# A change to a kernel

A Trainium2 kernel in raw Bass. Each change is traced through the code before it is run; then its result is given, and at the end why.

## The inputs

From the reference program:

~~~python
kernel_name = 'mk_gnn_resnorm_d4_gnn_r16_14e615'
~~~

The reference program's inputs, by name, type and shape:

~~~text
x: float32 [3125, 128]
src: int32 [53125]
dst: int32 [53125]
edge_attr_64: float32 [53125, 64]
edge_type_4: int32 [53125]
edge_weight: float32 [53125]
node_type_3: int32 [3125]
L0_gnn_W_R: float32 [4, 256, 128]
L0_gnn_b_R: float32 [4, 128]
L0_gnn_W_Q: float32 [4, 128, 128]
L0_gnn_b_Q: float32 [4, 128]
L0_gnn_W_K: float32 [4, 128, 128]
L0_gnn_b_K: float32 [4, 128]
L0_gnn_W_V: float32 [4, 128, 128]
L0_gnn_b_V: float32 [4, 128]
L0_gnn_a_w: float32 [256, 1]
L0_gnn_a_b: float32 [1]
L1_gnn_W1: float32 [320, 128]
L1_gnn_b1: float32 [128]
L1_gnn_W2: float32 [128, 128]
L1_gnn_b2: float32 [128]
L1_gnn_Wn: float32 [128, 128]
L1_gnn_bn: float32 [128]
L1_gnn_gamma: float32 [128]
L1_gnn_beta: float32 [128]
L2_gnn_global_context: float32 [64]
L2_gnn_Wk: float32 [3, 128, 128]
L2_gnn_Wq: float32 [3, 128, 128]
L2_gnn_Wv: float32 [3, 128, 128]
L2_gnn_rel_att: float32 [8, 16, 16]
L2_gnn_rel_msg: float32 [8, 16, 16]
L2_gnn_rel_pri: float32 [8]
L2_gnn_Wa: float32 [3, 128, 128]
L2_gnn_skip: float32 [3]
L2_gnn_ln_g: float32 [128]
L2_gnn_ln_b: float32 [128]
L2_gnn_film_w: float32 [64, 256]
L2_gnn_film_b: float32 [256]
~~~

## The kernel

This version passes the check below. Parts that the changes do not touch are left out, as marked.

~~~python
from contextlib import ExitStack
import concourse.bass as bass
from concourse import mybir
from concourse.alu_op_type import AluOpType as ALU
ACT = mybir.ActivationFunctionType
AX = mybir.AxisListType
F32 = mybir.dt.float32
I32 = mybir.dt.int32
P = 128
N = 3125
D = 128
E = 53125
J = 4
GE = J * P
Q = -(-E // GE)
T = Q * J
R = 4
H, DH = 8, 16
NT = 3
REL = 64
CTX = 64
K4 = 4
NGRP = -(-(N + 1 + P) // GE)
NP = NGRP * GE
WIN = 32
# ... lines 26 to 28 left out
BUCKET = 64
NB = -(-(N + 1) // BUCKET)
U = 4
KN = 5
GN = KN * P
NG = -(-N // GN)
CH = 13
NCH = Q // CH
RING = 2 * CH
NODES = NG * GN
REACH = 64
NEAR = 16
NEAR_KEYS = NEAR * R
# ... lines 42 to 44 left out
READY = [E // N * GN * (g + 1) // GE + 1 for g in range(NG - 1)] + [Q - 1]
SAFE = [E // N * GN * (g + 1) // GE - 3 for g in range(NG - 1)] + [Q - 1]
def build(nc, x, src, dst, edge_attr_64, edge_type_4, edge_weight, node_type_3,
# ... lines 48 to 65 left out
    near_row = dram("group_offsets", [Q, GE])
# ... lines 67 to 72 left out
    def sb(name, shape, dt=F32):
        return top.enter_context(nc.sbuf_tensor(name, shape, dt))
    ident = sb("ident", [P, P])
# ... lines 76 to 82 left out
    through = sb("through", [H, Q + 2])
    wide = sb("wide", [1, 6], I32)
    lane = sb("lane", [P, P // WIN])
# ... lines 86 to 94 left out
    def lay_out(src_t, w_t, near_t, part_t):
        with ExitStack() as ctx:
            def tmp(name, shape, dt=F32):
                return ctx.enter_context(nc.sbuf_tensor(name, shape, dt))
            def sem(name):
                return ctx.enter_context(nc.semaphore(name))
# ... lines 101 to 276 left out
                    def turn(n, frm):
                        for j in range(J):
                            mm = pe.transpose(ps[n][:, j, :], frm[:, j * P:(j + 1) * P], ident[0:Q, 0:Q])
                        mm.then_inc(turned, 1)
# ... lines 281 to 306 left out
    def scope(ctx, tag, slots=2):
        taken = []
        def sem(name):
            taken.append(nc.alloc_semaphore(f"{tag}_{name}"))
            return taken[-1]
# ... lines 312 to 315 left out
        return (lambda name, shape, dt=F32: ctx.enter_context(nc.sbuf_tensor(f"{tag}_{name}", shape, dt)),
                lambda name, shape: ctx.enter_context(nc.psum_tensor(f"{tag}_{name}", shape, F32)),
# ... lines 318 to 357 left out
    def hold(eng, semaphore, count):
        if not (isinstance(count, int) and count <= 0):
            eng.wait_ge(semaphore, count)
    def node_rows(table, g):
        return table[g * GN:(g + 1) * GN, :].rearrange("(a k) f -> a (k f)", k=KN)
    def of_nodes(sums, g, k, step=1, r=0):
        first = (g * GN + k) * step + r
        return sums[:, first:first + (P - 1) * KN * step + 1:KN * step]
# ... lines 366 to 444 left out
                    def turn(g):
                        pe.wait_ge(x_in[g % 2], 16 * (g // 2 + 1))
                        hold(pe, xt_ready, g)
                        for k in range(KN):
                            mm = pe.transpose(ps_x[:, k, :], xg[:, g % 2, k, :], ident[:, :])
                        mm.then_inc(turned, 1)
                    def project(g):
                        pe.wait_ge(xt_ready, g + 1)
                        for k in range(KN):
                            at = KN * g + k
                            hold(pe, up_out, at - 1)
                            pe.matmul(ps_up[at % 2][:, :], xt[:, g % 2, k, :], w_up[:, :, :].rearrange("f r g -> f (r g)"), start=True, stop=True).then_inc(up_mm, 1)
                            hold(pe, low_out, at - 1)
                            pe.matmul(ps_low[at % 2][:, :], xt[:, g % 2, k, :], w_low[:, :, :].rearrange("f r g -> f (r g)"), start=True, stop=True).then_inc(low_mm, 1)
# ... lines 459 to 468 left out
                    def copy_x(g):
                        act.wait_ge(turned, g + 1)
                        hold(act, low_mm, KN * (g - 1))
                        act.copy(xt[:, g % 2, :, :], ps_x[:, 0:KN, :]).then_inc(xt_ready, 1)
# ... lines 473 to 521 left out
    def rel_layer(u_cols, agg, share, parts):
        with ExitStack() as ctx:
            tmp, psum, sem, pair = scope(ctx, "e0")
            GS, SLOTS, WS, KS, SS, AHEAD = 6, CH + 8, 3, 2, 2, CH + 8
            gathered = tmp("gathered", [P, GS, J, 2 * D])
            rel = tmp("rel", [P, SLOTS, J, D])
            keys, window = tmp("keys", [NEAR_KEYS, KS, GE]), tmp("window", [NEAR_KEYS, WS, J, D])
            spread = tmp("spread", [NEAR_KEYS, SS, GE])
# ... lines 530 to 539 left out
            ps_r = [psum(f"ps_r{s}", [P, J, D]) for s in range(3)]
            ps_a = [psum(f"ps_a{s}", [P, 512]) for s in range(2)]
# ... lines 542 to 558 left out
            ps_n = psum("ps_n", [P, 2, 512])
# ... lines 560 to 563 left out
            links_in, cleared, set_up = sem("links_in"), sem("cleared"), sem("set_up")
            ends_laid, ends_mm, ends_out, linked, step, j_exped, weights_mm, at_nodes, joint_mm, joint_out = (sem(n) for n in
                ("ends_laid", "ends_mm", "ends_out", "linked", "step", "j_exped", "weights_mm", "at_nodes", "joint_mm", "joint_out"))
            weights_in, h_mm, negated, elu_exped, elu, with_x, stat, aggr, eps, rooted, flipped, normed = (sem(n) for n in
                ("weights_in", "h_mm", "negated", "elu_exped", "elu", "with_x", "stat", "aggr", "eps", "rooted", "flipped", "normed"))
            x_in = [sem(f"x_in{g}") for g in range(NG)]
            turned, xt_ready, tab_mm, rows_out, stored = (sem(n) for n in ("turned", "xt_ready", "tab_mm", "rows_out", "stored"))
            JOIN, PARTS, N_WEIGHTS = 15, 13, 3 + J
            pairs = [(0, 2), (2, 4), (4, KN)]
            flat = lambda a: a.rearrange("r q n -> r (q n)")
            spread_made, expanded, joined, shaped, scaled, reduced = (sem(n) for n in
# ... lines 575 to 577 left out
            node_marked, marked, distant, parted_keys, summed, added, shared, parted, tiles_told = (sem(n) for n in
# ... lines 579 to 642 left out
            def pe_program(pe, nw, early):
# ... lines 644 to 717 left out
                def turn(g):
                    pe.wait_ge(normed, g + 1)
                    for k in range(KN):
                        mm = pe.transpose(tiles_n[:, k, :], x_sb[:, g, k, :], ident[:, :])
                    mm.then_inc(turned, 1)
# ... lines 723 to 755 left out
            def act_program(act, nw, early):
# ... lines 757 to 764 left out
                def mark_nodes(p, w):
# ... lines 766 to 768 left out
                    for j in range(J):
                        far = act.activation(distance[:, j, 0:n], marked_by, ACT.Abs, bias=tile_part_t[:, p * J + j:p * J + j + 1], scale=-1.0)
# ... lines 771 to 811 left out
                def copy_x(g):
                    act.wait_ge(turned, g + 1)
                    act.wait_ge(elu, g + 1)
                    act.copy(xt[:, :, :], tiles_n).then_inc(xt_ready, 1)
                def table_rows(g, n):
                    a, b = pairs[n]
                    if n == 0:
                        hold(act, stored, 32 * g)
                    act.wait_ge(tab_mm, 3 * g + n + 1)
                    act.copy(rows[:, :, a:b, :].rearrange("p h k f -> p k h f"),
                             ps_n[:, n % 2, 0:(b - a) * 2 * D].rearrange("p (k h f) -> p k h f", h=2, f=D)).then_inc(rows_out, 1)
# ... lines 823 to 862 left out
            def dve_program(dve, nw, early):
# ... lines 864 to 875 left out
                def mark(p, w):
                    c, i = divmod(p, CH)
                    at = nw * p + w
                    hold(dve, summed, at - 1)
                    dve.wait_ge(node_marked, at + 1)
                    dve.wait_ge(attn_ready, c + 1)
                    dve.tensor_tensor(typed[:, at % 2, :, :, :], onehot[:, at % 2, :, :].unsqueeze(3).to_broadcast([P, J, TCOLS, R]),
                                      attn[:, c % 2, i, :, :].unsqueeze(2).to_broadcast([P, J, TCOLS, R]), ALU.mult).then_inc(marked, 1)
# ... lines 884 to 1001 left out
                def join_scale(g):
# ... lines 1003 to 1016 left out
                    for n in range(2):
                        a = n * (GN // 2)
                        hot = dve.tensor_scalar(at_node[:, a:a + GN // 2], iota[0:Q, 0:GN // 2], float(g * GN + a), first_s[:, 0:1], ALU.add, ALU.is_equal)
                    hot.then_inc(at_nodes, 1)
# ... lines 1021 to 1035 left out
                def add_all(p):
                    bases = window_bases([dve.engine], p)
                    for w in range(nw):
                        if nw > 1:
                            mark(p, w)
                        add(p, w, bases)
                dve.tensor_reduce(of_tile[:, :], ident[0:J * R, 0:J * R].rearrange("p (j r) -> p j r", r=R), AX.X, ALU.add).then_inc(tiles_told, 1)
                dve.wait_ge(tiles_told, 1)
                by_type = ident[0:CROWS, 0:CROWS].rearrange("p (r i) -> p r i", i=CH)
# ... lines 1045 to 1048 left out
                if nw > 1:
                    dve.memset(onehot[:, :, :, :], 0.0).then_inc(cleared, 1)
                    dve.wait_ge(cleared, 1)
                for t, g, part in turns(early):
                    c, late = divmod(t - 3, CH)
# ... lines 1054 to 1065 left out
                    if nw == 1 and 0 <= p + 1 < Q:
                        mark(p + 1, 0)
# ... lines 1068 to 1102 left out
                @block.vector
                def _(dve):
                    tiles_and_spread(dve, lambda nw, early: dve_program(dve, nw, early))
# ... lines 1106 to 1130 stand in the diff
            att, msg, pri = tmp("att", [P, H, DH]), tmp("msg", [P, H, DH]), tmp("pri", [P, H])
            zeros = tmp("zeros", [P, D])
            types, mask = tmp("types", [P, NG, KN], I32), tmp("mask", [P, NT, NG * KN])
            r1, y, z, v, y2 = (tmp(n, [P, 2, KN, D]) for n in ("r1", "y", "z", "v", "y2"))
            masked, xt = tmp("masked", [P, 2, KN, NT, D]), tmp("xt", [P, 2, NT, D])
            rows, q_rows = tmp("rows", [P, 2, KN, 2 * D]), tmp("q_rows", [P, 2, KN, D])
            stats, mean_var = tmp("stats", [P, 2, KN, 6]), tmp("mean_var", [P, 2, KN, 2])
# ... lines 1138 to 1144 stand in the diff
            stat2, aggr2, eps2, rooted2, flipped2, normed2, masked_made = (sem(n) for n in
                ("stat2", "aggr2", "eps2", "rooted2", "flipped2", "normed2", "masked_made"))
            x_turned, xt_ready, tab_mm, kv_out, q_out, pads_st = (sem(n) for n in ("x_turned", "xt_ready", "tab_mm", "kv_out", "q_out", "pads_st"))
            stored = pair("stored")
            below_made, shifted_down, by_edge_in = sem("below_made"), sem("shifted_down"), sem("by_edge_in")
            N_WEIGHTS = 9 + 2 * H
            wide_b = lambda a: a[:, :].unsqueeze(1).to_broadcast([P, KN, D])
# ... lines 1152 to 1161 stand in the diff
                    hold(pool, h_mm, q - GS + 1)
                    pool.nop(nofuse=True)
                    for j in range(J):
                        pool.indirect_dma_start(gathered[:, q % GS, j, :], None, msg_table,
                                                bass.IndirectOffsetOnAxis(ap=src_idx[:, q * J + j:q * J + j + 1], axis=0)).then_inc(src_in[q % GS], 16)
            def sync_program(sp, nw, early):
# ... lines 1168 to 1182 stand in the diff
                        sp.dma_start(lhs[0:REACH, at % WS, :], msg_window[bass.ds(base + w * REACH, REACH), :]).then_inc(win_in[at % WS], 16)
                def store(g):
                    s = g % 2
# ... lines 1186 to 1191 left out
                sp.wait_ge(cleared, 4)
                for s in range(WS):
                    sp.dma_start(lhs[REACH:REACH + REL, s, :], L1_gnn_W1[2 * D:, :]).then_inc(weights_in, 16)
                sp.dma_start(w2[:, :], L1_gnn_W2).then_inc(weights_in, 16)
                sp.dma_start(b1[:, :], L1_gnn_b1.rearrange("(f a) -> f a", a=1)).then_inc(weights_in, 16)
# ... lines 1197 to 1203 stand in the diff
                    if t < Q:
                        load(t)
                    if t == 2:
                        sp.dma_start(wn[:, :], L1_gnn_Wn).then_inc(node_weights_in, 16)
                        for to, frm in ((bn, L1_gnn_bn), (gamma, L1_gnn_gamma), (beta, L1_gnn_beta)):
# ... lines 1209 to 1218 left out
                for t in sorted(late):
                    store(late[t])
                sp.wait_ge(pads_st, 16 * 4)
# ... lines 1222 to 1267 stand in the diff
                    for n, w in enumerate((wk, wv)):
                        hold(pe, w_out, n)
                        for t in range(NT):
                            mm = pe.transpose(ps_x[:, t, :], w[:, t, :], ident[:, :])
                        mm.then_inc(w_mm, 1)
                    pe.wait_ge(w_out, 2)
                    pe.wait_ge(ready, 2)
                    for t in range(NT):
                        hold(pe, w_out, 2 + t)
                        pe.matmul(ps_r[:, 0:D], wkt[:, 0, t, :], att[:, :, :].rearrange("c h o -> c (h o)"), start=True, stop=True)
                        pe.matmul(ps_r[:, D:2 * D], wkt[:, 1, t, :], msg[:, :, :].rearrange("c h o -> c (h o)"), start=True, stop=True).then_inc(w_mm, 1)
# ... lines 1279 to 1286 stand in the diff
                    pe.wait_ge(masked_made, g + 1)
                    pe.wait_ge(w_out, 2 + NT)
                    hold(pe, xt_ready, at)
                    for t in range(NT):
                        mm = pe.transpose(ps_x[:, t, :], masked[:, g % 2, k, t, :], ident[:, :])
                    mm.then_inc(x_turned, 1)
                def project(at):
                    pe.wait_ge(xt_ready, at + 1)
                    hold(pe, q_out, at)
                    for t in range(NT):
                        mm = pe.matmul(ps_r[:, 0:C], xt[:, at % 2, t, :], w_all[:, t, :], start=(t == 0), stop=(t == NT - 1))
                    mm.then_inc(tab_mm, 1)
# ... lines 1299 to 1315 stand in the diff
                    if t == 6:
# ... lines 1317 to 1343 stand in the diff
                        act.copy(wkt[:, n, :, :], ps_x[:, 0:NT, :]).then_inc(w_out, 1)
                    act.wait_ge(node_weights_in, 16 * N_WEIGHTS)
                    for t in range(NT):
                        act.wait_ge(w_mm, 3 + t)
                        act.copy(w_all[:, t, 0:2 * D], ps_r[:, 0:2 * D]).then_inc(w_out, 1)
                def first_root(g):
                    act.wait_ge(eps, g + 1)
                    hold(act, flipped, g - 1)
                    act.activation(root[:, g % 2, :], var_eps[:, g % 2, :], ACT.Sqrt).then_inc(rooted, 1)
                def second_root(g):
                    act.wait_ge(eps2, g + 1)
                    hold(act, flipped2, g - 1)
                    act.activation(root2[:, g % 2, :], var_eps2[:, g % 2, :], ACT.Sqrt).then_inc(rooted2, 1)
                def copy_x(at):
                    act.wait_ge(x_turned, at + 1)
                    hold(act, tab_mm, at - 1)
                    act.copy(xt[:, at % 2, :, :], ps_x[:, 0:NT, :]).then_inc(xt_ready, 1)
                def table_rows(at):
                    g, k = divmod(at, KN)
                    if k == 0:
                        hold(act, stored[g % 2], 32 * (g // 2))
                    act.wait_ge(tab_mm, at + 1)
                    act.copy(rows[:, g % 2, k, :], ps_r[:, 0:2 * D]).then_inc(kv_out, 1)
# ... lines 1367 to 1407 stand in the diff
                        at = nw * q + w
# ... lines 1409 to 1415 stand in the diff
                                      accum_out=below[:, n:n + 1]).then_inc(below_made, 1)
                def weights():
                    dve.wait_ge(node_weights_in, 16 * N_WEIGHTS)
                    dve.tensor_scalar(pri[:, :], pri[:, :], DH ** -0.5, None, ALU.mult).then_inc(ready, 1)
                    for t in range(NT):
                        dve.tensor_scalar(mask[:, t, :], types[:, :, :].rearrange("p g k -> p (g k)"), float(t), None, ALU.is_equal).then_inc(masks, 1)
                    dve.wait_ge(ready, 1)
                    dve.tensor_tensor(att[:, :, :], att[:, :, :], pri[:, :].unsqueeze(2).to_broadcast([P, H, DH]), ALU.mult).then_inc(ready, 1)
# ... lines 1424 to 1432 stand in the diff
                                                 op0=ALU.max, op1=ALU.add).then_inc(summed, 1)
                        dve.wait_ge(summed, g + 1)
                        stats_of(dve, y[:, s, :, :], stats[:, s, :, :], mean_var[:, s, :, :], var_eps[:, s, :], stat, aggr, eps, g + 1)
                def norm(g):
# ... lines 1437 to 1445 left out
                    dve.tensor_tensor(r1[:, s, :, :], z[:, s, :, :], wide_b(gamma), ALU.mult).then_inc(scaled, 1)
                    dve.wait_ge(scaled, 2 * g + 2)
                    dve.tensor_tensor(y2[:, s, :, :], r1[:, s, :, :], v[:, s, :, :], ALU.add).then_inc(again, 1)
                    dve.wait_ge(again, g + 1)
                    stats_of(dve, y2[:, s, :, :], stats2[:, s, :, :], mean_var2[:, s, :, :], var_eps2[:, s, :], stat2, aggr2, eps2, g + 1)
                def norm_again(g):
# ... lines 1452 to 1460 left out
                    for k in range(KN):
                        for t in range(NT):
                            mk = dve.tensor_scalar(masked[:, s, k, t, :], x_sb[:, g, k, :], mask[:, t, g * KN + k:g * KN + k + 1], None, ALU.mult)
                    mk.then_inc(masked_made, 1)
                dve.memset(agg1[:, :], 0.0).then_inc(cleared, 1)
                dve.memset(att[:, :, :], 0.0).then_inc(cleared, 1)
                dve.memset(msg[:, :, :], 0.0).then_inc(cleared, 1)
                dve.memset(zeros[:, :], 0.0).then_inc(cleared, 1)
                dve.tensor_scalar(steps_down[:, :], iota[:, :], -1.0, None, ALU.mult).then_inc(cleared, 1)
                dve.tensor_scalar(bounds[:, :], iota[:, 0:NB], float(BUCKET), None, ALU.mult).then_inc(cleared, 1)
                dve.wait_ge(cleared, 6)
# ... lines 1472 to 1488 stand in the diff
                    if t == 6:
                        weights()
# ... lines 1491 to 1494 left out
                        dve.tensor_copy(bucket[:, :], bucket_i[:, :]).then_inc(shifted_down, 1)
                    if t in range(FIRST_BOUND, FIRST_BOUND + NB):
# ... lines 1497 to 1507 stand in the diff
                def _(pool):
                    pool_program(pool)
# ... lines 1510 to 1521 left out
    def head_and_rows(agg2, parts, below, bucket, first_bucket, bucket_base):
        with ExitStack() as ctx:
            tmp, psum, sem, pair = scope(ctx, "e2")
            ROWS = CH * H
            RING, WS = 24, 3
            SIZES = [CH] * NCH
            PARTS = len(SIZES)
            AT = [sum(SIZES[:c]) for c in range(PARTS + 1)]
            SOFT_AT = [AT[c + 1] for c in range(PARTS)]
            NODE_STEPS = 17
            chunk_of = [(c, i) for c in range(PARTS) for i in range(SIZES[c])]
            kv = tmp("kv", [P, RING, J, 2 * D])
            offsets, window = tmp("offsets", [P, WS, GE]), tmp("window", [P, WS, D])
            spread = tmp("spread", [P, 2, GE])
# ... lines 1536 to 1543 left out
            onehot, weighted = tmp("onehot", [P, 2, J, REACH + 2]), tmp("weighted", [P, 2, J, D])
# ... lines 1545 to 1551 left out
            wa = tmp("wa", [P, NT, D])
            gain, own, shift = tmp("gain", [P, D]), tmp("own", [P, D]), tmp("shift", [P, D])
            context = tmp("context", [CTX, 1])
            skip, alpha = tmp("skip", [P, NT]), tmp("alpha", [P, NT])
            types, mask = tmp("types", [P, NG, KN], I32), tmp("mask", [P, NT, NG * KN])
# ... lines 1557 to 1562 left out
            TU, RS, PIECE = 2 * J, 6, 4
            minus_after, renew = tmp("minus_after", [P, P]), tmp("renew", [P, NB, TU])
            inside, tally = tmp("inside", [P, 2, NB, TU]), tmp("tally", [P, 2, NB, TU])
            carry, picked = tmp("carry", [P, 2, NB]), tmp("picked", [P, NB, TU])
# ... lines 1567 to 1582 left out
            ps_a = [psum(f"ps_a{s}", [P, 512]) for s in range(2)]
# ... lines 1584 to 1587 left out
            ps_n = [psum(f"ps_n{s}", [P, 512]) for s in range(2)]
            cleared, set_up = sem("cleared"), sem("set_up")
            win_in, offsets_in, src_in, sent = pair("win_in", WS), pair("offsets_in", WS), pair("src_in", RING), pair("sent", RING)
            own_stored = pair("own_stored", NG)
            prepared, bucketed, scanned, carried, counted, chosen, ranked, placed, tagged, starts_mm, starts_out, based = (sem(n) for n in
                ("prepared", "bucketed", "scanned", "carried", "counted", "chosen", "ranked", "placed", "tagged", "starts_mm", "starts_out", "based"))
            SAID, BASES = 4, 4 * (Q // PIECE)
            links_in = sem("links_in")
            distant, spread_made, expanded, taken, reduced, weighed, marked, marked_far, summed, parted, added = (sem(n) for n in
                ("distant", "spread_made", "expanded", "taken", "reduced", "weighed", "marked", "marked_far", "summed", "parted", "added"))
            apart_made = sem("apart_made")
            rows_turned, soft, exped, back_turned, attn_ready, ends_laid, ends_mm, ends_out = (sem(n) for n in
# ... lines 1600 to 1602 left out
            weights_in, pre, sig, film_mm, h_mm, kept, blended, stat, aggr, eps, rooted, flipped, shaped = (sem(n) for n in
# ... lines 1604 to 1606 left out
            SOFT, JOIN, N_WEIGHTS, SET_UP = 9, 16, 8, 4
# ... lines 1608 to 1719 left out
            def pe_program(pe, nw, gw, early):
# ... lines 1721 to 1814 left out
                for t, ps, g, part in turns(early):
# ... lines 1816 to 1827 left out
                    turn = count_of(t, early)
# ... lines 1829 to 1844 left out
            def act_program(act, nw, gw, early):
# ... lines 1846 to 1855 left out
                def mark(p):
                    hold(act, summed, nw * (p - 1))
                    for j in range(J):
                        far = act.activation(onehot[:, p % 2, j, :], marks[:, :], ACT.Abs, bias=part_t[:, p * J + j:p * J + j + 1], scale=-1.0)
                    far.then_inc(apart_made, 1)
                    act.wait_ge(apart_made, p + 1)
                    act.activation(onehot[:, p % 2, :, :], onehot[:, p % 2, :, :], ACT.Relu, bias=1.0, scale=-1.0).then_inc(marked, 1)
# ... lines 1863 to 1877 left out
                def first_root(g):
                    act.wait_ge(eps, g + 1)
                    hold(act, flipped, g)
                    act.activation(root[:, :], var_eps[:, :], ACT.Sqrt).then_inc(rooted, 1)
                def second_root(g):
                    act.wait_ge(eps2, g + 1)
                    hold(act, flipped2, g)
                    act.activation(root2[:, :], var_eps2[:, :], ACT.Sqrt).then_inc(rooted2, 1)
# ... lines 1886 to 1913 left out
            def dve_program(dve, nw, gw, early):
# ... lines 1915 to 1921 left out
                def mark(u):
# ... lines 1923 to 1946 left out
                def base_piece(b):
                    n, side = divmod(b, 2)
# ... lines 1949 to 2069 left out
                def join_shares(g):
# ... lines 2071 to 2087 left out
                    for n in range(2):
                        a = n * (GN // 2)
                        hot = dve.tensor_scalar(at_node[:, a:a + GN // 2], iota[0:Q, 0:GN // 2], float(g * GN + a), first_s[:, 0:1], ALU.add, ALU.is_equal)
# ... lines 2091 to 2192 left out
                for t, ps, g, part in turns(early):
# ... lines 2194 to 2200 left out
                    turn = count_of(t, early)
# ... lines 2202 to 2249 left out
                    turn = count_of(t - 1, early)
# ... lines 2251 to 2268 left out
    def last_nodes(first_bucket, bucket_base):
        with ExitStack() as ctx:
            tmp, psum, sem, pair = scope(ctx, "n3")
            RS, HS, SIDE = 3, 4, 2 * BUCKET
            PER = 4
# ... lines 2274 to 2277 left out
            bias, y, z = (tmp(n, [P, 2, KN, D]) for n in ("bias", "y", "z"))
            stats, mean_var = tmp("stats", [P, 2, KN, 6]), tmp("mean_var", [P, 2, KN, 2])
            var_eps, root, inverse = (tmp(n, [P, 2, KN]) for n in ("var_eps", "root", "inverse"))
            ps_a = [psum(f"ps_a{s}", [P, SIDE]) for s in range(2)]
            ps_n = [psum(f"ps_n{s}", [P, 8, D]) for s in range(2)]
            rows_in = pair("rows_in", RS)
            cleared, moved, shifted, marked, distant, marked_a, summed, added, n_mm, own_made, mixed, stat, aggr, eps, rooted, flipped, normed = (sem(n) for n in
# ... lines 2285 to 2322 left out
            def pe_program(pe, nw, early):
# ... lines 2324 to 2335 left out
                def update(g):
                    pe.wait_ge(added, nw * (min(READY[g], Q - 1) + 1))
                    hold(pe, mixed, g - 1)
                    for k in range(KN):
                        mm = pe.matmul(ps_n[g % 2][:, k, :], of_nodes(sums, g, k), ident[:, :], start=True, stop=True)
                    mm.then_inc(n_mm, 1)
# ... lines 2342 to 2346 left out
            def act_program(act, nw, early):
                def mark(q):
                    by_s = marks_of(q, nw)[1]
                    c = q // PER
                    act.wait_ge(shifted, c + 1)
                    hold(act, marked_a, by_s)
                    for j in range(J):
                        far = act.activation(distance[:, j, :], iota[:, 0:SIDE], ACT.Abs, bias=apart[:, c % 2, q % PER, j:j + 1], scale=-1.0)
                    far.then_inc(distant, 1)
                    hold(act, summed, q - HS + 1)
                    act.wait_ge(distant, by_s + 1)
                    act.activation(onehot[:, q % HS, :, :], distance[:, :, :], ACT.Relu, bias=1.0, scale=-1.0).then_inc(marked_a, 1)
                def own(g):
                    hold(act, mixed, g - 1)
                    act.mul(bias[:, g % 2, :, :], x_sb[:, g, :, :], 1.25).then_inc(own_made, 1)
                def first_root(g):
                    act.wait_ge(eps, g + 1)
                    hold(act, flipped, g - 1)
                    act.activation(root[:, g % 2, :], var_eps[:, g % 2, :], ACT.Sqrt).then_inc(rooted, 1)
# ... lines 2366 to 2372 left out
            def dve_program(dve, nw, early):
# ... lines 2374 to 2378 left out
                def mark(q, w):
                    at = nw * q + w
                    c = q // PER
                    dve.wait_ge(shifted, c + 1)
                    hold(dve, summed, at - HS + 1)
                    dve.tensor_tensor(onehot[:, at % HS, :, :], iota[:, 0:SIDE].unsqueeze(1).to_broadcast([P, J, SIDE]),
                                      apart[:, c % 2, q % PER, :].unsqueeze(2).to_broadcast([P, J, SIDE]), ALU.is_equal).then_inc(marked, 1)
                def add(q, w, base):
                    at = nw * q + w
                    to = bass.ds(base + w * SIDE, SIDE)
                    dve.wait_ge(summed, at + 1)
                    hold(dve, added, at)
                    dve.tensor_tensor(sums[:, to], sums[:, to], ps_a[at % 2][:, :], ALU.add).then_inc(added, 1)
# ... lines 2392 to 2394 left out
                def mix(g):
# ... lines 2396 to 2398 left out
                    dve.scalar_tensor_tensor(out=y[:, s, :, :], in0=ps_n[s][:, 0:KN, :], scalar=0.75,
                                             in1=bias[:, s, :, :], op0=ALU.mult, op1=ALU.add).then_inc(mixed, 1)
                    dve.wait_ge(mixed, g + 1)
# ... lines 2402 to 2411 left out
                dve.memset(sums[:, :], 0.0).then_inc(cleared, 1)
                dve.wait_ge(cleared, 1)
                if nw == 1:
                    shift(0)
                    mark(0, 0)
                    mark(1, 0)
                for t, g, part in turns(early):
                    if nw > 1 and t < Q:
# ... lines 2420 to 2422 left out
                        for w in range(nw):
                            if w:
                                dve.wait_ge(marked, nw * t + w)
                                dve.tensor_scalar(apart[:, t // PER % 2, t % PER, :], apart[:, t // PER % 2, t % PER, :], float(SIDE), None, ALU.subtract).then_inc(moved, 1)
                                dve.wait_ge(moved, (nw - 1) * t + w)
                            mark(t, w)
                            add(t, w, base)
                    if nw == 1 and t + 2 < Q:
                        if (t + 2) % PER == 0:
                            shift((t + 2) // PER)
                        if not by_scalar(t + 2, nw):
                            mark(t + 2, 0)
# ... lines 2435 to 2453 left out
    with ExitStack() as layer0:
# ... lines 2455 to 2458 left out
        with ExitStack() as front:
            by_edge = [front.enter_context(nc.sbuf_tensor(f"first_{n}", [P, T], F32)) for n in ("src_t", "w_t", "minus_near_t", "part_t")]
# ... lines 2461 to 2463 left out
    src_t, w_t, near_t, part_t = (sb(n, [P, T]) for n in ("src_t", "w_t", "minus_near_t", "part_t"))
# ... lines 2465 to 2467 left out
    agg1 = layer1.enter_context(nc.sbuf_tensor("agg1", [P, NODES + GE], F32))
    messages(agg1, below, tile_part_t)
# ... lines 2470 to 2477 left out
def kernel(**inputs):
    import numpy as np
    import concourse.bacc as bacc
    from concourse.bass_utils import run_bass_kernel_spmd
# ... lines 2482 to 2488 stand in the diff
    build(nc, **args)
    result = run_bass_kernel_spmd(nc, [arrays], core_ids=[0])
    return result.results[0]["out_0_dram"]
~~~

## The check

Each version is built for the chip and then run in the instruction-level simulator with its race detector on. The run must end, and the outputs must be finite and agree with the reference within bounds. A version can fail by a data race, a semaphore race, a deadlock, NaN or inf, wrong values, a read of memory that it has not written, or a refusal by the build. The simulator fills memory that was never written with NaN and refuses most reads of bytes that still belong to an earlier tile. The race detector takes semaphore waits and drains, with what follows from them, as order. Queue order serves between TensorE's matmuls and transposes, except in the row-tile case below; on another engine it does not order a compute instruction's write after an earlier compute instruction's read, whatever the distance. It also counts as data races, when nothing orders them, two engines on one PSUM bank and 32-partition quadrant, reads included; two matmuls from different row tiles of one tiling mode into one bank and quadrant; and two Pool instructions in which different Q7 cores both read or both write the same 16 partitions, the cores being counted from each operand's start partition. A wait on an engine's compute instruction covers its earlier compute instructions. Most reads of SBUF or PSUM bytes last written under another tensor's name are refused, padding included.

## Change 1, to the kernel above

~~~diff
--- before.py
+++ after.py
@@ -1106,25 +1106,29 @@
     def messages(agg1, below, bucket):
         with ExitStack() as ctx:
             tmp, psum, sem, pair = scope(ctx, "e1")
-            GS, WS, HS = 6, 4, 6
+            GS, WS, HS, KS, AS, MS = 8, 4, 8, 3, 3, 3
             C = 3 * D
             PASSES = GE // REACH
             FIRST_BOUND = 12
+            L_MARK, L_HIDE, L_SEND, L_BIAS, L_RELU, L_COLLECT, L_ADD = 2, 1, 2, 3, 3, 4, 5
+            UPDATE, FIRST_ROOT, NORM, SECOND_ROOT, AGAIN, TURN = (0, 2), 5, 6, 7, 8, 9
+            PARTS = TURN + 2 * (KN - 1) + 5
             w2 = tmp("w2", [P, D])
             b1, b2 = tmp("b1", [P, 1]), tmp("b2", [P, D])
             gathered = tmp("gathered", [P, GS, J, D])
-            mixed = tmp("mixed", [P, HS, J, REACH + REL])
+            picks = tmp("picks", [P, HS, J, REACH])
             bounds, lower, bucket_i = tmp("bounds", [P, NB]), tmp("lower", [P, 2, T]), tmp("bucket_i", [P, T], I32)
             hot, steps_down = tmp("hot", [P, PASSES - 1, J, REACH]), tmp("steps_down", [P, GE])
-            lhs, rhs = tmp("lhs", [P, WS, D]), tmp("rhs", [P, 2, GE])
-            hidden, shifted, message = (tmp(n, [P, 2, J, D]) for n in ("hidden", "shifted", "message"))
-            ps_t, ps_m, ps_a = psum("ps_t", [P, J, P]), psum("ps_m", [P, J, D]), psum("ps_a", [P, REACH])
-            ps_h = [psum(f"ps_h{s}", [P, J, D]) for s in range(2)]
+            lhs, rhs = tmp("lhs", [P, WS, D]), tmp("rhs", [P, HS, GE])
+            offsets, far = tmp("offsets", [REACH, KS, GE]), tmp("far", [REACH, GE])
+            hidden = tmp("hidden", [P, AS, J, D])
+            shifted, message = (tmp(n, [P, MS, J, D]) for n in ("shifted", "message"))
+            ps_h = [psum(f"ps_h{s}", [P, J, D]) for s in range(AS)]
+            ps_m = [psum(f"ps_m{s}", [P, J, D]) for s in range(MS)]
             weights_in, win_in, attr_in, src_in = sem("weights_in"), pair("win_in", WS), pair("attr_in", HS), pair("src_in", GS)
-            cleared, tail_in, marked, turned, copied, sides_mm, h_mm, h_out, m_mm, biased, m_out, a_mm, added = (sem(n) for n in
-                ("cleared", "tail_in", "marked", "turned", "copied", "sides_mm", "h_mm", "h_out", "m_mm", "biased", "m_out", "a_mm", "added"))
-            full = (E - (Q - 1) * GE) // P
-            rest = E - (Q - 1) * GE - full * P
+            near_in = pair("near_in", KS)
+            cleared, marked, spread_made, sides_mm, h_mm, h_out, m_mm, biased, m_out, a_mm, added = (sem(n) for n in
+                ("cleared", "marked", "spread_made", "sides_mm", "h_mm", "h_out", "m_mm", "biased", "m_out", "a_mm", "added"))
             wn, bn, gamma, beta = tmp("wn", [P, D]), tmp("bn", [P, D]), tmp("gamma", [P, D]), tmp("beta", [P, D])
             wk, wv, wkt = tmp("wk", [P, NT, D]), tmp("wv", [P, NT, D]), tmp("wkt", [P, 2, NT, D])
             w_all = tmp("w_all", [P, NT, C])
@@ -1138,7 +1142,8 @@
             var_eps, root, inverse = (tmp(n, [P, 2, KN]) for n in ("var_eps", "root", "inverse"))
             stats2, mean_var2 = tmp("stats2", [P, 2, KN, 6]), tmp("mean_var2", [P, 2, KN, 2])
             var_eps2, root2, inverse2 = (tmp(n, [P, 2, KN]) for n in ("var_eps2", "root2", "inverse2"))
-            ps_n, ps_x, ps_r = psum("ps_n", [P, K4, D]), psum("ps_x", [P, K4, D]), psum("ps_r", [P, 512])
+            ps_x, ps_r = psum("ps_x", [P, K4, D]), psum("ps_r", [P, 512])
+            ps_a = [ps_x[:, NT, n * REACH:(n + 1) * REACH] for n in range(2)] + [ps_r[:, C + n * REACH:C + (n + 1) * REACH] for n in range(2)]
             node_weights_in, ready, w_mm, w_out, masks, n_mm, n_out, summed, stat, aggr, eps, rooted, flipped, normed, scaled, again = (sem(n) for n in
                 ("node_weights_in", "ready", "w_mm", "w_out", "masks", "n_mm", "n_out", "summed", "stat", "aggr", "eps", "rooted", "flipped", "normed",
                  "scaled", "again"))
@@ -1152,10 +1157,10 @@
             def turns(early):
                 steps, at = {}, -1
                 for g in range(NG):
-                    at = max(READY[g] + 5 if early and g < NG - 1 else Q + 4, at + 1)
-                    for part in range(KN + 8):
+                    at = max(READY[g] + L_ADD + 1 if early and g < NG - 1 else Q + L_ADD, at + 1)
+                    for part in range(PARTS):
                         steps[at + part] = (g, part)
-                    at += KN + 7
+                    at += PARTS - 1
                 return [(t, *steps.get(t, (None, None))) for t in range(at + 1)]
             def pool_program(pool):
                 for q in range(Q):
@@ -1168,15 +1173,10 @@
                 def load(q):
                     base = group_base_of(sp.engine, q)
                     hold(sp, sides_mm, nw * (q - HS + 1))
-                    hold(sp, a_mm, nw * (q - HS + 1))
-                    s = q % HS
-                    if q < Q - 1:
-                        sp.dma_start(mixed[:, s, :, REACH:REACH + REL], edge_attr_64[q * GE:(q + 1) * GE, :].rearrange("(j p) f -> p j f", p=P)).then_inc(attr_in[s], 16)
-                    else:
-                        sp.dma_start(mixed[0:rest, s, full, REACH:REACH + REL], edge_attr_64[E - rest:E, :]).then_inc(tail_in, 16)
-                        sp.wait_ge(tail_in, 16)
-                        sp.dma_start(mixed[:, s, 0:full, REACH:REACH + REL],
-                                     edge_attr_64[q * GE:q * GE + full * P, :].rearrange("(j p) f -> p j f", p=P)).then_inc(attr_in[s], 16)
+                    hold(sp, spread_made, nw * (q - KS + 1))
+                    sp.dma_start(offsets[:, q % KS, :], near_row[q:q + 1, :].broadcast_to([REACH, GE])).then_inc(near_in[q % KS], 16)
+                    n = min(GE, E - q * GE)
+                    sp.dma_start(rhs[REACH:REACH + REL, q % HS, 0:n], edge_attr_64[:, q * GE:q * GE + n]).then_inc(attr_in[q % HS], 16)
                     for w in range(nw):
                         at = nw * q + w
                         hold(sp, sides_mm, at - WS + 1)
@@ -1197,7 +1197,7 @@
                 sp.dma_start(b2[:, :], across(L1_gnn_b2, D)).then_inc(weights_in, 16)
                 late = {}
                 for t, g, part in turns(early):
-                    if part == KN + 7:
+                    if part == PARTS - 1:
                         late[t + 5] = g
                     if t in late:
                         store(late.pop(t))
@@ -1222,46 +1222,35 @@
                 sp.wait_ge(stored[0], 32 * (-(-NG // 2)))
                 sp.wait_ge(stored[1], 32 * (NG // 2))
             def pe_program(pe, nw, early):
-                def sides(q):
-                    s, s2 = q % HS, q % 2
-                    pe.wait_ge(attr_in[s], 16 * (q // HS + 1))
-                    pe.wait_ge(marked, q + 1)
-                    hold(pe, h_out, q - 1)
-                    for w in range(nw):
-                        at = nw * q + w
-                        hold(pe, copied, at)
-                        for j in range(J):
-                            if w == 0:
-                                mm = pe.transpose(ps_t[:, j, :], mixed[:, s, j, :], ident[:, :])
-                            else:
-                                mm = pe.transpose(ps_t[0:REACH, j, :], hot[:, w - 1, j, :], ident[:, :])
-                        mm.then_inc(turned, 1)
-                        if nw > 1:
-                            first_layer(q, w)
                 def first_layer(q, w):
                     at = nw * q + w
-                    k = P if w == 0 else REACH
+                    k, side = (P, rhs[:, q % HS, :]) if w == 0 else (REACH, far[:, :])
+                    if w == 0:
+                        pe.wait_ge(attr_in[q % HS], 16 * (q // HS + 1))
+                        hold(pe, h_out, q - AS + 1)
                     pe.wait_ge(win_in[at % WS], 16 * (at // WS + 1))
-                    pe.wait_ge(copied, at + 1)
-                    pe.matmul(ps_h[q % 2][:, :, :], lhs[0:k, at % WS, :], rhs[0:k, at % 2, :], start=(w == 0), stop=False, skip_group_check=True).then_inc(sides_mm, 1)
+                    pe.wait_ge(spread_made, at + 1)
+                    pe.matmul(ps_h[q % AS][:, :, :], lhs[0:k, at % WS, :], side, start=(w == 0), stop=False, skip_group_check=True).then_inc(sides_mm, 1)
                 def own(q):
                     pe.wait_ge(src_in[q % GS], 16 * J * (q // GS + 1))
                     for j in range(J):
-                        mm = pe.matmul(ps_h[q % 2][:, j, :], gathered[:, q % GS, j, :], ident[:, :], start=False, stop=True, skip_group_check=True)
+                        mm = pe.matmul(ps_h[q % AS][:, j, :], gathered[:, q % GS, j, :], ident[:, :], start=False, stop=True, skip_group_check=True)
                     mm.then_inc(h_mm, 1)
                 def send(q):
                     pe.wait_ge(h_out, q + 1)
-                    hold(pe, biased, q)
+                    hold(pe, biased, q - MS + 1)
                     for j in range(J):
-                        mm = pe.matmul(ps_m[:, j, :], hidden[:, q % 2, j, :], w2[:, :], start=True, stop=True)
+                        mm = pe.matmul(ps_m[q % MS][:, j, :], hidden[:, q % AS, j, :], w2[:, :], start=True, stop=True)
                     mm.then_inc(m_mm, 1)
                 def collect(q):
                     pe.wait_ge(m_out, q + 1)
+                    pe.wait_ge(marked, q + 1)
                     for w in range(nw):
-                        hold(pe, added, nw * q + w)
+                        at = nw * q + w
+                        hold(pe, added, at - 3)
                         for j in range(J):
-                            picked = mixed[:, q % HS, j, 0:REACH] if w == 0 else hot[:, w - 1, j, :]
-                            mm = pe.matmul(ps_a[:, :], message[:, q % 2, j, :], picked, start=(j == 0), stop=(j == J - 1))
+                            picked = picks[:, q % HS, j, :] if w == 0 else hot[:, w - 1, j, :]
+                            mm = pe.matmul(ps_a[at % 4], message[:, q % MS, j, :], picked, start=(j == 0), stop=(j == J - 1))
                         mm.then_inc(a_mm, 1)
                 def weights():
                     pe.wait_ge(node_weights_in, 16 * N_WEIGHTS)
@@ -1279,8 +1268,11 @@
                 def update(g, half):
                     pe.wait_ge(added, nw * (min(READY[g], Q - 1) + 1))
                     hold(pe, n_out, 2 * g + half)
-                    for k in range(K4 * half, KN if half else K4):
-                        mm = pe.matmul(ps_n[:, k % K4, :], of_nodes(agg1, g, k), wn[:, :], start=True, stop=True)
+                    hold(pe, xt_ready, KN * g)
+                    if g == 0:
+                        pe.wait_ge(w_out, 2)
+                    for k in range(NT * half, KN if half else NT):
+                        mm = pe.matmul(ps_x[:, k % NT, :], of_nodes(agg1, g, k), wn[:, :], start=True, stop=True)
                     mm.then_inc(n_mm, 1)
                 def turn(at):
                     g, k = divmod(at, KN)
@@ -1299,17 +1291,16 @@
                 pe.wait_ge(weights_in, 16 * (WS + 3))
                 for t, g, part in turns(early):
                     if nw == 1:
-                        if 0 <= t - 1 < Q:
-                            first_layer(t - 1, 0)
-                            own(t - 1)
                         if t < Q:
-                            sides(t)
-                        if 0 <= t - 2 < Q:
-                            send(t - 2)
-                        if 0 <= t - 3 < Q:
-                            collect(t - 3)
+                            first_layer(t, 0)
+                            own(t)
+                        if 0 <= t - L_SEND < Q:
+                            send(t - L_SEND)
+                        if 0 <= t - L_COLLECT < Q:
+                            collect(t - L_COLLECT)
                     elif t < Q:
-                        sides(t)
+                        for w in range(nw):
+                            first_layer(t, w)
                         own(t)
                         send(t)
                         collect(t)
@@ -1317,27 +1308,22 @@
                         weights()
                     if g is None:
                         continue
-                    if part < 2:
-                        update(g, part)
-                    if 6 <= part < KN + 6:
-                        turn(KN * g + part - 6)
-                    if 7 <= part < KN + 7:
-                        project(KN * g + part - 7)
+                    if part in UPDATE:
+                        update(g, UPDATE.index(part))
+                    k, odd = divmod(part - TURN, 2)
+                    if odd == 0 and 1 <= k <= KN:
+                        project(KN * g + k - 1)
+                    if odd == 0 and 0 <= k < KN:
+                        turn(KN * g + k)
             def act_program(act, nw, early):
-                def copy(q, w):
-                    at = nw * q + w
-                    k = P if w == 0 else REACH
-                    act.wait_ge(turned, at + 1)
-                    hold(act, sides_mm, at - 1)
-                    act.copy(rhs[0:k, at % 2, :], ps_t[0:k, :, :].rearrange("k j e -> k (j e)")).then_inc(copied, 1)
                 def hide(q):
                     act.wait_ge(h_mm, q + 1)
-                    hold(act, m_mm, q - 1)
-                    act.activation(hidden[:, q % 2, :, :], ps_h[q % 2][:, :, :], ACT.Relu, bias=b1[:, 0:1]).then_inc(h_out, 1)
+                    hold(act, m_mm, q - AS + 1)
+                    act.activation(hidden[:, q % AS, :, :], ps_h[q % AS][:, :, :], ACT.Relu, bias=b1[:, 0:1]).then_inc(h_out, 1)
                 def send(q):
                     act.wait_ge(biased, q + 1)
-                    hold(act, a_mm, nw * (q - 1))
-                    act.activation(message[:, q % 2, :, :], shifted[:, q % 2, :, :], ACT.Relu).then_inc(m_out, 1)
+                    hold(act, a_mm, nw * (q - MS + 1))
+                    act.activation(message[:, q % MS, :, :], shifted[:, q % MS, :, :], ACT.Relu).then_inc(m_out, 1)
                 def weights():
                     for n in range(2):
                         act.wait_ge(w_mm, n + 1)
@@ -1367,41 +1353,44 @@
                     act.copy(q_rows[:, g % 2, k, :], ps_r[:, 2 * D:C]).then_inc(q_out, 1)
                 act.wait_ge(weights_in, 16 * (WS + 3))
                 for t, g, part in turns(early):
-                    if g is not None:
-                        if part == 2:
-                            first_root(g)
-                        if part == 4:
-                            second_root(g)
-                        if 8 <= part:
-                            table_rows(KN * g + part - 8)
-                        if 7 <= part < KN + 7:
-                            copy_x(KN * g + part - 7)
                     if nw == 1:
-                        if 0 <= t - 1 < Q:
-                            hide(t - 1)
-                        if t < Q:
-                            copy(t, 0)
-                        if 0 <= t - 2 < Q:
-                            send(t - 2)
+                        if 0 <= t - L_HIDE < Q:
+                            hide(t - L_HIDE)
+                        if 0 <= t - L_RELU < Q:
+                            send(t - L_RELU)
                     elif t < Q:
-                        for w in range(nw):
-                            copy(t, w)
                         hide(t)
                         send(t)
                     if t == 6:
                         weights()
+                    if g is None:
+                        continue
+                    if part == FIRST_ROOT:
+                        first_root(g)
+                    if part == SECOND_ROOT:
+                        second_root(g)
+                    k, odd = divmod(part - TURN, 2)
+                    if odd == 0 and 2 <= k < KN + 2:
+                        table_rows(KN * g + k - 2)
+                    if odd == 0 and 1 <= k <= KN:
+                        copy_x(KN * g + k - 1)
             def dve_program(dve, nw, early):
+                def spread(q, w):
+                    at = nw * q + w
+                    side = rhs[0:REACH, q % HS, :] if w == 0 else far[:, :]
+                    dve.wait_ge(near_in[q % KS], 16 * (q // KS + 1))
+                    hold(dve, sides_mm, at if w else nw * (q - HS + 1))
+                    dve.tensor_scalar(side, offsets[:, q % KS, :], -float(w * REACH), lane[0:REACH, 0:1], ALU.add, ALU.is_equal).then_inc(spread_made, 1)
                 def mark(q):
                     hold(dve, a_mm, nw * (q - (HS if nw == 1 else 1) + 1))
-                    hold(dve, turned, nw * (q - HS + 1))
                     near = near_t[:, q * J:(q + 1) * J].unsqueeze(2).to_broadcast([P, J, REACH])
                     for w in range(1, nw):
                         dve.tensor_tensor(hot[:, w - 1, :, :], steps_down[:, w * REACH:(w + 1) * REACH].unsqueeze(1).to_broadcast([P, J, REACH]), near, ALU.is_equal)
-                    dve.tensor_tensor(mixed[:, q % HS, :, 0:REACH], steps_down[:, 0:REACH].unsqueeze(1).to_broadcast([P, J, REACH]), near, ALU.is_equal).then_inc(marked, 1)
+                    dve.tensor_tensor(picks[:, q % HS, :, :], steps_down[:, 0:REACH].unsqueeze(1).to_broadcast([P, J, REACH]), near, ALU.is_equal).then_inc(marked, 1)
                 def bias(q):
                     dve.wait_ge(m_mm, q + 1)
-                    hold(dve, m_out, q - 1)
-                    dve.tensor_tensor(shifted[:, q % 2, :, :], ps_m[:, :, :], b2[:, :].unsqueeze(1).to_broadcast([P, J, D]), ALU.add).then_inc(biased, 1)
+                    hold(dve, m_out, q - MS + 1)
+                    dve.tensor_tensor(shifted[:, q % MS, :, :], ps_m[q % MS][:, :, :], b2[:, :].unsqueeze(1).to_broadcast([P, J, D]), ALU.add).then_inc(biased, 1)
                 def add(q):
                     base = group_base_of(dve.engine, q)
                     for w in range(nw):
@@ -1409,7 +1398,7 @@
                         to = bass.ds(base + w * REACH, REACH)
                         dve.wait_ge(a_mm, at + 1)
                         hold(dve, added, at)
-                        dve.tensor_tensor(agg1[:, to], agg1[:, to], ps_a[:, :], ALU.add).then_inc(added, 1)
+                        dve.tensor_tensor(agg1[:, to], agg1[:, to], ps_a[at % 4], ALU.add).then_inc(added, 1)
                 def count(n):
                     hold(dve, below_made, n - 1)
                     dve.tensor_scalar(lower[:, n % 2, :], src_t[:, :], float(BUCKET * n), 0.0, ALU.is_lt, ALU.add,
@@ -1424,9 +1413,9 @@
                     dve.wait_ge(masks, NT)
                 def update(g, half):
                     s = g % 2
-                    a, b = (K4, KN) if half else (0, K4)
+                    a, b = (NT, KN) if half else (0, NT)
                     dve.wait_ge(n_mm, 2 * g + half + 1)
-                    dve.tensor_tensor(r1[:, s, a:b, :], ps_n[:, 0:b - a, :], bn[:, :].unsqueeze(1).to_broadcast([P, b - a, D]), ALU.add).then_inc(n_out, 1)
+                    dve.tensor_tensor(r1[:, s, a:b, :], ps_x[:, 0:b - a, :], bn[:, :].unsqueeze(1).to_broadcast([P, b - a, D]), ALU.add).then_inc(n_out, 1)
                     if half:
                         dve.wait_ge(n_out, 2 * g + 2)
                         dve.scalar_tensor_tensor(out=y[:, s, :, :], in0=r1[:, s, :, :], scalar=0.0, in1=x_sb[:, g, :, :],
@@ -1472,17 +1461,22 @@
                 dve.wait_ge(weights_in, 16 * (WS + 3))
                 dve.wait_ge(by_edge_in, 16 * 4)
                 if nw == 1:
-                    mark(0)
-                    mark(1)
+                    for q in range(L_MARK):
+                        spread(q, 0)
+                        mark(q)
                 for t, g, part in turns(early):
                     if nw == 1:
-                        if t + 2 < Q:
-                            mark(t + 2)
-                        if 0 <= t - 4 < Q:
-                            add(t - 4)
-                        if 0 <= t - 2 < Q:
-                            bias(t - 2)
+                        if t + L_MARK < Q:
+                            spread(t + L_MARK, 0)
+                        if 0 <= t - L_BIAS < Q:
+                            bias(t - L_BIAS)
+                        if t + L_MARK < Q:
+                            mark(t + L_MARK)
+                        if 0 <= t - L_ADD < Q:
+                            add(t - L_ADD)
                     elif t < Q:
+                        for w in range(nw):
+                            spread(t, w)
                         mark(t)
                         bias(t)
                         add(t)
@@ -1497,11 +1491,11 @@
                         count(t - FIRST_BOUND)
                     if g is None:
                         continue
-                    if part < 2:
-                        update(g, part)
-                    if part == 3:
+                    if part - 2 in UPDATE:
+                        update(g, UPDATE.index(part - 2))
+                    if part == NORM:
                         norm(g)
-                    if part == 5:
+                    if part == AGAIN:
                         norm_again(g)
             with nc.Block() as block:
                 @block.gpsimd
@@ -2482,7 +2476,7 @@
     nc = bacc.Bacc("TRN2", target_bir_lowering=False, num_devices=1)
     arrays, args = {}, {}
     for name, value in inputs.items():
-        a = np.ascontiguousarray(value)
+        a = np.ascontiguousarray(np.asarray(value).T if name == "edge_attr_64" else value)
         arrays[f"in_{name}_dram"] = a
         args[name] = nc.dram_tensor(f"in_{name}_dram", a.shape, mybir.dt.from_np(a.dtype), kind="ExternalInput").ap()
     args["out"] = nc.dram_tensor("out_0_dram", OUT[0], mybir.dt.from_np(np.dtype(OUT[1])), kind="ExternalOutput").ap()
~~~

### Trace

1. The hunks, in order:
   - Constants: GS 6→8, HS 6→8, new KS, AS, MS = 3, lags L_*, the UPDATE..TURN schedule, PARTS = 9+8+5 = 22.
   - Buffers: `mixed` becomes `picks`; `rhs` has HS slots; `offsets` and `far` are new; `hidden` has AS slots, `shifted` and `message` have MS.
   - PSUM: `ps_t`, `ps_n` and the separate `ps_a` go. `ps_h` and `ps_m` have three tensors each. `ps_a` becomes four slices of `ps_x` and `ps_r`.
   - Semaphores: `near_in` and `spread_made` are new; `tail_in`, `turned`, `copied` go.
   - `load`: brings `near_row` and a transposed `edge_attr_64` straight into `rhs`.
   - PE: `sides` goes; `first_layer`, `own`, `send`, `collect`, `update` are re-slotted.
   - ACT: `copy` goes. DVE: `spread` is added, `mark`, `bias`, `add` and `update` change.
   - Host: `edge_attr_64` is transposed.

2. Sizes. N = 3125, E = 53125, GE = 512, so Q = 104 and the last group has 53125 − 103·512 = 389 edges. GN = 640, NG = 5.
   PSUM: `ps_h` takes 3 banks ([P, 4, 128] fp32 = 2 KiB), `ps_m` 3, `ps_x` 1, `ps_r` 1, which is 8 of 8. It fits exactly.
   SBUF change: `picks` −4096, `gathered` +4096, `rhs` +12288, `offsets` +6144, `far` +2048, `hidden` +2048, `shifted` and `message` +4096, giving about 26 KiB of growth. The full total depends on allocations that are left out, so it cannot be formed.

3. Is `rhs` written in full before it is read? Rows 0:64 are written by `spread` on DVE, announced by `spread_made`. Rows 64:128 come by `rhs[REACH:REACH + REL, q % HS, 0:n]`, announced by `attr_in`. At q = 103, slot 7, n = 389: columns 389..511 keep what q = 95 put there. They are written, finite bytes of the same tensor, and the old tail likewise left old rows in `mixed` for padded edges. Closed by q = 7, 15, ..., 95 having filled that slot.

4. Can a refill overtake a reader? `load(8)` has `hold(sp, sides_mm, nw * (q - HS + 1))` = 1, so group 0's first layer is done. `offsets` at q = 3 waits for `spread_made` ≥ 1, and `spread(3)` waits for `near_in[0]` ≥ 32. `spread(8)` holds `sides_mm` ≥ 1. These slots hold.
   The sign and origin of `near_row` and `lane[0:REACH, 0:1]` are set in lines left out; `mark` uses `steps_down` = −iota against `minus_near_t`, which is consistent with a positive offset in `near_row`.

5. Could the new lags deadlock? For nw = 1, at t = 5 PE runs `first_layer(5)`, `own(5)`, `send(3)`, `collect(1)`. `send(3)` needs `h_out` ≥ 4, from ACT's `hide(3)` at t = 4. `collect(1)` needs `m_out` ≥ 2, from ACT at t = 4, which needs `biased` ≥ 2, from DVE at t = 4. `bias(1)` needs `m_mm` ≥ 2, from PE at t = 3. Every wait points to an earlier turn, so no cycle appears there. At t = 6 the three `weights` pieces meet after their edge work, and DVE's `add(1)` needs only `a_mm` ≥ 2 from PE's t = 5. No cycle.

6. Do accumulation groups disturb each other in the shared banks? `collect` runs j = 0..3 with start at j = 0, with no other matmul between them on PE. `project` likewise runs t = 0..2 together. The Trainium skill's PSUM page says a starting matmul clears the flags of the whole bank on its quadrants but keeps the data, so finished results survive. The values are safe in this respect.

7. Is each bank reserved to one engine at a time? The slices are
   `ps_a = [ps_x[:, NT, n * REACH:(n + 1) * REACH] for n in range(2)] + [ps_r[:, C + n * REACH:...] for n in range(2)]`.
   So at % 4 = 0 and 1 both lie in the `ps_x` bank (columns 384..447 and 448..511), and 2 and 3 both lie in the `ps_r` bank. Consecutive groups share a bank, on all 128 partitions.
   The writer is `collect(q)` on PE, with `hold(pe, added, at - 3)`; the reader is `add(q)` on DVE, with `dve.wait_ge(a_mm, at + 1)`. The hold protects the slot's own bytes: group 4 rewrites slot 0 only when `added` ≥ 1. It says nothing of the neighbouring slot.

8. First trip by hand, nw = 1. `collect(0)` at PE's t = 4 writes slot 0 and raises `a_mm` to 1. `add(0)` at DVE's t = 5 waits for `a_mm` ≥ 1 and reads slot 0 in the `ps_x` bank. `collect(1)` at PE's t = 5 writes slot 1 in that bank; its hold is −2, hence no wait.
   Does another wait order them? PE has by then waited for `spread_made` ≥ 6 (DVE t = 3), `h_out` ≥ 4, `biased` ≥ 1, `m_out` ≥ 2 (through `biased` ≥ 2, DVE t = 4) and `marked` ≥ 2. All come from DVE work before `add(0)`. In the other direction, DVE has waited for `m_mm` ≥ 3 through `bias(2)`, from PE's t = 4, and `a_mm` ≥ 1; neither covers `collect(1)`. The pair is unordered.

9. Middle trip, q = 41, slot 1. The hold asks for `added` ≥ 38, covering adds 0..37. Through `m_out` ≥ 42 and `bias(41)` on DVE, which follows `add(38)` in queue order, it reaches add 38 at most. `add(40)` reads slot 0 of the same bank and waits only for `a_mm` ≥ 41. Unordered again.
   For nw > 1, `collect(q)` writes w = 0 then w = 1 with the hold at at − 3, while `add` may be reading w = 0; at = 0 and 1 share the bank too, so the other path has the same fault.

10. Other users of these banks. PE's `weights` transposes into `ps_x[:, t, :]` at t = 6, and ACT copies `ps_x[:, 0:NT, :]`, while `add` and `collect` use column block 3. `copy_x` and `table_rows` on ACT read `ps_x` and `ps_r` with waits on `x_turned` and `tab_mm` only, so nothing in these waits names the adds. Further conflicts of the same kind are open there.

11. Weighing. The Trainium skill's PSUM page puts the hazard at bank × quadrant, disjoint columns included, and the detector counts such a pair without order as a data race. The pair `collect(1)` and `add(0)` arises in the first groups on every path and is not dependent on data. The unprinted sign of `near_row` and the space total are minor doubts beside it. The forecast is a data race on the `ps_x` bank between PE and DVE.

Verdict before the run: it fails with a data race (chance of passing: 4 in 100).

### Result

The version failed with a data race.

~~~text
PsumBankConflict: PSUM bank conflict (core 0): DVE READ(e1_ps_x) and the earlier PE WRITE(e1_ps_x) both use PSUM bank 6, partitions 0-31, and nothing orders them: the earlier instruction is PE instruction #1435 and engine DVE is only synchronized with PE instructions through #1425.
Prior Instruction I-139036 :  PE Matmult wait:S[e1_marked]>=2 out=[dt.float32@e1_ps_x_set+448:[[512, 128], [1, 64]]] in=[dt.float32@e1_picks_set+256:[[2048, 128], [1, 64]], dt.float32@e1_message_set+512:[[1536, 128], [1, 128]]] start_tensor_calc=True stop_tensor_calc=False tile_size=(128, 128) tile_position=(0, 0) 
Current Instruction I-151906 : DVE TensorTensor out=[dt.float32@agg1_set:R[DVE_tmp_151909][[3712, 128], [1, 64]]] in=[dt.float32@agg1_set:R[DVE_tmp_151909][[3712, 128], [1, 64]], dt.float32@e1_ps_x_set+384:[[512, 128], [1, 64]]] op=AluOpType.add  update:S[e1_added]++1
~~~

## Trying a fix

Steps 7 and 8 found this: PE #1435 at ps_x+448 (`marked` ≥ 2, picks+256) is `collect(1)`; the read at +384 is `add(0)`; DVE knows PE only through #1425. `ps_a` needs its own bank with the full `added` hold; a third `ps_m` bank pays. Step 10's sharing goes too.

~~~diff
--- before.py
+++ after.py
@@ -1125,5 +1125,5 @@
             shifted, message = (tmp(n, [P, MS, J, D]) for n in ("shifted", "message"))
             ps_h = [psum(f"ps_h{s}", [P, J, D]) for s in range(AS)]
-            ps_m = [psum(f"ps_m{s}", [P, J, D]) for s in range(MS)]
+            ps_m = [psum(f"ps_m{s}", [P, J, D]) for s in range(2)]
             weights_in, win_in, attr_in, src_in = sem("weights_in"), pair("win_in", WS), pair("attr_in", HS), pair("src_in", GS)
             near_in = pair("near_in", KS)
@@ -1144,5 +1144,5 @@
             var_eps2, root2, inverse2 = (tmp(n, [P, 2, KN]) for n in ("var_eps2", "root2", "inverse2"))
             ps_x, ps_r = psum("ps_x", [P, K4, D]), psum("ps_r", [P, 512])
-            ps_a = [ps_x[:, NT, n * REACH:(n + 1) * REACH] for n in range(2)] + [ps_r[:, C + n * REACH:C + (n + 1) * REACH] for n in range(2)]
+            ps_a = psum("ps_a", [P, 512])
             node_weights_in, ready, w_mm, w_out, masks, n_mm, n_out, summed, stat, aggr, eps, rooted, flipped, normed, scaled, again = (sem(n) for n in
                 ("node_weights_in", "ready", "w_mm", "w_out", "masks", "n_mm", "n_out", "summed", "stat", "aggr", "eps", "rooted", "flipped", "normed",
@@ -1239,7 +1239,7 @@
                 def send(q):
                     pe.wait_ge(h_out, q + 1)
-                    hold(pe, biased, q - MS + 1)
+                    hold(pe, biased, q - 1)
                     for j in range(J):
-                        mm = pe.matmul(ps_m[q % MS][:, j, :], hidden[:, q % AS, j, :], w2[:, :], start=True, stop=True)
+                        mm = pe.matmul(ps_m[q % 2][:, j, :], hidden[:, q % AS, j, :], w2[:, :], start=True, stop=True)
                     mm.then_inc(m_mm, 1)
                 def collect(q):
@@ -1248,8 +1248,8 @@
                     for w in range(nw):
                         at = nw * q + w
-                        hold(pe, added, at - 3)
+                        hold(pe, added, at)
                         for j in range(J):
                             picked = picks[:, q % HS, j, :] if w == 0 else hot[:, w - 1, j, :]
-                            mm = pe.matmul(ps_a[at % 4], message[:, q % MS, j, :], picked, start=(j == 0), stop=(j == J - 1))
+                            mm = pe.matmul(ps_a[:, 0:REACH], message[:, q % MS, j, :], picked, start=(j == 0), stop=(j == J - 1))
                         mm.then_inc(a_mm, 1)
                 def weights():
@@ -1391,5 +1391,5 @@
                     dve.wait_ge(m_mm, q + 1)
                     hold(dve, m_out, q - MS + 1)
-                    dve.tensor_tensor(shifted[:, q % MS, :, :], ps_m[q % MS][:, :, :], b2[:, :].unsqueeze(1).to_broadcast([P, J, D]), ALU.add).then_inc(biased, 1)
+                    dve.tensor_tensor(shifted[:, q % MS, :, :], ps_m[q % 2][:, :, :], b2[:, :].unsqueeze(1).to_broadcast([P, J, D]), ALU.add).then_inc(biased, 1)
                 def add(q):
                     base = group_base_of(dve.engine, q)
@@ -1399,5 +1399,5 @@
                         dve.wait_ge(a_mm, at + 1)
                         hold(dve, added, at)
-                        dve.tensor_tensor(agg1[:, to], agg1[:, to], ps_a[at % 4], ALU.add).then_inc(added, 1)
+                        dve.tensor_tensor(agg1[:, to], agg1[:, to], ps_a[:, 0:REACH], ALU.add).then_inc(added, 1)
                 def count(n):
                     hold(dve, below_made, n - 1)
~~~

Each `collect` now waits for the preceding `add`, and `ps_a` shares no bank. PSUM stays at 3 + 2 + 1 + 1 + 1 = 8 banks. For nw = 1, PE turn t waits for DVE turn t in `collect`, while DVE turn t needs PE only through t − 1; `send` needs `biased` from DVE turn t − 1. No cycle arises there. The remaining risk is a hidden fault in the left-out lines or in the sign of `near_row`, which weighs moderately. Chance of passing: 82 in 100.

The patched version passed the check.

The run confirms that the patched version builds, ends and meets the bounds with no reported race; it was not run on a chip. The patch cures the fault: with one `ps_a` bank, `hold(pe, added, at)` is the order the bank needs. It gives up `collect` running beside the preceding `add`, four `ps_a` slots and one of three `ps_m` banks. The cut of `ps_m` was not tested alone. The sign of `near_row`, open in the forecast, passed.

## Why change 1 failed

The rule that decides is bank × 32-partition quadrant, disjoint columns included, in the check and in the Trainium skill's PSUM page. A hold on a slot's own bytes does not order accesses to its neighbour. Before the change `ps_a` was a PSUM tensor of its own, and `hold(pe, added, nw * q + w)` made every write wait for the preceding `add`. A chip is exposed too: that page measures errors and wrong reads when such accesses overlap in time. Not run.

The trace in hindsight. Step 8 decided it, naming `collect(1)` and `add(0)`.

Step 1 has `load` bring `near_row` straight into `rhs`. It goes to `offsets`, and `spread` makes rows 0:64 of `rhs` from it.

Step 5, "Every wait points to an earlier turn", is false: ACT's `send(1)` and DVE's `bias(1)` are both at t = 4. There is still no cycle, since `bias(1)` waits on PE's t = 3. Also, "needs only `a_mm` ≥ 2" omits `hold(dve, added, at)`, which is 1 there.

Step 7, "Consecutive groups share a bank", holds only within the slot pairs 0, 1 and 2, 3: groups 1 and 2 do not share one.

Step 8, "All come from DVE work", is false: `h_out` and `m_out` are raised by ACT.

Step 9, "waits only for `a_mm` ≥ 41", omits `hold(dve, added, at)` again, which is 40 there and is raised by DVE itself.

Step 10, "`x_turned` and `tab_mm` only", is false: `table_rows` also holds `stored[g % 2]` when k is 0. Its further conflicts were not shown by a run; the patched version has no `ps_a` slot in `ps_x` or `ps_r`.

Step 11, "on every path", is false for this pair: with nw > 1, `collect(1)` waits through `m_out` for `bias(1)`, which DVE queues after `add(0)`. There the pair is the one step 9 gives, two windows of one group.

Steps 2 and 4 left the SBUF total and the sign of `near_row` to unprinted lines. The build settles that the total fits, and the passing run of the patched version, which keeps `near_row`, settles the sign.

To carry over. When accumulators are packed as column slices of one PSUM bank, check that waits order each matmul against every read or write by another engine in that bank on the same 32-partition quadrants, not only against those of its own slot.
